# A change to a kernel

A Trainium2 kernel in raw Bass. Each change is traced through the code before it is run; then its result is given, and at the end why.

## The inputs

From the reference program:

~~~python
kernel_name = 'mk_gnn_resnorm_d2_gnn_r8_10e588'
~~~

The reference program's inputs, by name, type and shape:

~~~text
x: float32 [2500, 256]
src: int32 [82500]
dst: int32 [82500]
edge_type_8: int32 [82500]
edge_weight1: float32 [82500, 1]
L0_gnn_basis: float32 [2, 8, 256, 256]
L0_gnn_coeff: float32 [2, 8, 8]
L0_gnn_bias: float32 [2, 256]
L1_gnn_W_in: float32 [256, 256]
L1_gnn_b_in: float32 [256]
L1_gnn_W_agg: float32 [3, 256, 256]
L1_gnn_W_self: float32 [3, 256, 256]
L1_gnn_b_hid: float32 [3, 256]
L1_gnn_W_out: float32 [256, 256]
L1_gnn_b_out: float32 [256]
~~~

## The kernel

This version passes the check below. Parts that the changes do not touch are left out, as marked.

~~~python
from contextlib import ExitStack
import concourse.bass as bass
from concourse import mybir
F32 = mybir.dt.float32
BF16 = mybir.dt.bfloat16
F32R = mybir.dt.float32r
U8 = mybir.dt.uint8
F16 = mybir.dt.float16
I32 = mybir.dt.int32
ALU = mybir.AluOpType
ACT = mybir.ActivationFunctionType
AX = mybir.AxisListType.X
N = 2500
D = 256
E = 82500
R = 8
T = 645
LASTP = E - (T - 1) * 128
TA = 3
NA = 215
SW = 10
TW = SW * TA
NW = 22
ZC = 144
NB = 320
NS = 8 * NB
JB = 20
PB = 125
CH = 500
NC = 5
NG = 16
NSL = 8
AHEAD = 6
NR = 8
EARLY = 8
SELF = 5
FIRST = 16
WPE = 2
DG = 100
EPS = 1e-5
NCH = 122
TAIL = 12
def edge_rows(t):
    return 128 if t < T - 1 else LASTP
def apply_plan():
    plan = ({}, {})
    for l in range(2):
        for g in range(NW):
            end = min(TW * g + TW, T) - 1
            first, by = (41, 1) if l == 0 and g == 0 else (end + 4, 2) if g < NW - 2 else (end + 3, 1)
            for k in range(10 if l == 0 else 13):
                plan[l].setdefault(first + by * k, []).append((g, k))
    return plan
def adjacency_plan():
    plan, a = {}, 0
    for n in range(2 * T):
        while a < T and n >= 90 + a * 1.5 and not T - 10 <= n < T:
            plan.setdefault(n, []).append(a)
            a += 1
        if n == T - 1:
            while a < 375:
                plan.setdefault("between", []).append(a)
                a += 1
    assert a == T
    return plan
def chores_by(t):
    return min(NCH, sum(1 + (u % 3 == 0) if u < 40 else 1 - u % 2 for u in range(t + 1)))
STEPS = apply_plan()
COUNTS = adjacency_plan()
A_LOADS = [n for n in range(1069, 2 * T) if n % 3 == 0][:JB]
D_SUMS = [n for n in range(1140, 2 * T - 14) if n % 5 == 0][:N // DG]
def take(e, sem, v=1):
    e.wait_ge(sem, v)
    e.sem_clear(sem)
def program(nc, x, ramp, ramp_col, srcT, dstT, etT, wT, large, small, basis, coeff, bias, W_in, b_in, W_agg, W_self,
            b_rows, W_out, b_out, out):
    def dram(name, shape, dt=F32):
        return nc.dram_tensor(name, shape, dt, kind="Internal").ap()
# ... lines 79 to 82 left out
    H = [dram(f"H{i}_", (N, D)) for i in range(4)]
    Adw = Ad.rearrange("d (a b) -> (d a) b", b=NB)
    with ExitStack() as ctx:
        def sb(n, s, d):
            return ctx.enter_context(nc.sbuf_tensor(n, s, d))
        def sem(name):
            return ctx.enter_context(nc.semaphore(name))
        size = {F32: 4, I32: 4, BF16: 2, F16: 2, U8: 1}
        def lay(reg, *items):
            off, got = 0, []
            for shape, dt in items:
                n = 1
                for s in shape:
                    n *= s
                nb = (n * size[dt] + 31) // 32 * 32
                assert off + nb <= reg.shape[1] * 4, (shape, off + nb)
                v = reg[:, off // 4:(off + nb) // 4]
                v = (v if dt == F32 else v.bitcast(dt))[:, 0:n]
                if len(shape) == 2:
                    v = v.rearrange("p (a b) -> p a b", b=shape[1])
                elif len(shape) == 3:
                    v = v.rearrange("p (a b c) -> p a b c", b=shape[1], c=shape[2])
                got.append(v)
                off += nb
            return got
        wts = sb("wts", [128, 8, 2, 256], F32)
        idn = sb("idn", [128, 128], F32)
# ... lines 110 to 135 left out
        flag = sb("flag", [128, 1], I32)
        st = sb("st", [128, 4, 6], F32)
        sm = sb("sm", [128, 4, 4], F32)
        rdeg = sb("rdeg", [128, N], F32)
        hT = sb("hT", [128, 2, N], F32)
        RX = sb("RX", [128, 12800], F32)
        bas0, bas1, W1 = lay(RX, ((8, 2, 256), F32), ((8, 2, 256), F32), ((2, 2048), F32))
        bas = [bas0, bas1]
        A_sb = lay(RX, ((JB, N), U8))[0]
        df, sf, aq, offf, rowf = lay(hT[:, :, :].rearrange("p k n -> p (k n)"), *[((T,), F32)] * 3, ((NA,), F32), ((NB,), F32))
        with ExitStack() as inner:
            RY = inner.enter_context(nc.sbuf_tensor("RY", [128, 20480], F32))
        (Mr, Nr, Aw, Aw8, E2, G, S, Zs, W2, ZA, Ew, Pg, hw, h1w, xw, xT) = lay(
            RY, ((NSL, 128), BF16), ((NSL, NB), BF16), ((4, NB), BF16), ((4, NB), U8), ((2, 128), BF16), ((NG, 256), F32),
            ((NSL, 128), F32), ((2, 256), F32), ((2, 2048), F32), ((2, 16 * ZC), F32), ((2, 128), F32), ((2, 256), F32),
            ((2, 256), F32), ((2, 256), F32), ((2, 256), F32), ((2, 256), F32))
        ZA = ZA.rearrange("p s (q c) -> p s q c", c=ZC)
        diag = [v[:, k, h * 128:(h + 1) * 128] for v in (xw, xT) for k in range(2) for h in range(2)]
        Ar = sb("Ar", [128, NR, CH], F32R)
        hs = sb("hs", [128, JB, 2, 256], F32R)
        agT = sb("agT", [128, 2, 2, CH], F32)
        yb = sb("yb", [128, 4, 256], F32)
        ob = sb("ob", [128, 4, 256], F32)
        x1b = sb("x1b", [128, 4, 256], F32)
        assert EARLY * 512 + NR * CH <= 8512
        bank = [ctx.enter_context(nc.psum_tensor(f"bank{i}", [128, 512], F32)) for i in range(8)]
        s_src, s_dst, s_et, s_wgt, s_base, s_bas0, s_bas1, s_wts = (
            sem("s_" + n) for n in ("src", "dst", "et", "wgt", "base", "bas0", "bas1", "wts"))
        s_iota, s_prep, s_idn, s_zero, s_chk, s_red, s_flag = (
            sem("s_" + n) for n in ("iota", "prep", "idn", "zero", "chk", "red", "flag"))
        s_land = [sem(f"s_land{i}") for i in range(NG)]
        s_sel, s_sum = sem("s_sel"), sem("s_sum")
        s_zs, s_turn, s_za = sem("s_zs"), sem("s_turn"), sem("s_za")
        s_clear, s_carry1, s_prod, s_pg = sem("s_clear"), sem("s_carry1"), sem("s_prod"), sem("s_pg")
        s_hw, s_h1w, s_h1 = sem("s_hw"), sem("s_h1w"), sem("s_h1")
        s_xw = [sem("s_xw0"), sem("s_xw1")]
        s_res, s_bn, s_std, s_rec, s_x1, s_x1d = (sem("s_" + n) for n in ("res", "bn", "std", "rec", "x1", "x1d"))
        s_x1t, s_xT, s_win, s_put = (sem("s_" + n) for n in ("x1t", "xT", "win", "put"))
        s_chore, s_diag, s_w1p, s_w1c = (sem("s_" + n) for n in ("chore", "diag", "w1p", "w1c"))
        s_hot, s_cnt, s_e2, s_carry2, s_aw, s_aw8, s_ad = (sem("s_" + n) for n in ("hot", "cnt", "e2", "carry2", "aw", "aw8", "ad"))
        s_A, s_deg, s_dsum, s_dmax, s_rdeg = (sem("s_" + n) for n in ("A", "deg", "dsum", "dmax", "rdeg"))
        s_node, s_hi, s_lo = sem("s_node"), sem("s_hi"), sem("s_lo")
        s_arA, s_arD, s_agg, s_mean, s_self, s_sum2, s_relu = (
            sem("s_" + n) for n in ("arA", "arD", "agg", "mean", "self", "sum2", "relu"))
        s_x1b = [sem(f"s_x1b{i}") for i in range(4)]
# ... lines 181 to 185 left out
        def sp_setup(e):
            e.dma_start(di[:, :], dstT).then_inc(s_dst, 16)
            e.dma_start(ei[:, :], etT).then_inc(s_et, 16)
            e.dma_start(wgt[:, :], wT).then_inc(s_wgt, 16)
            for i, w in enumerate([W_in, W_agg[0], W_self[0], W_agg[1], W_self[1], W_agg[2], W_self[2], W_out]):
                e.dma_start(wts[:, i, :, :], w.rearrange("(k p) o -> p k o", p=128)).then_inc(s_wts, 16)
            for t_, s_ in ((b1, bias[0:1, :]), (b2, bias[1:2, :]), (bo, b_out)):
                e.dma_start(t_[:, :], s_.to_broadcast([128, 256])).then_inc(s_wts, 16)
            e.dma_start(bT[:, :], b_in).then_inc(s_wts, 16)
        def act_setup(e):
            e.dma_start(si[:, :], srcT).then_inc(s_src, 16)
            e.dma_start(ip[:, :], ramp_col).then_inc(s_iota, 16)
            e.dma_start(rowf, ramp.to_broadcast([128, NB])).then_inc(s_iota, 16)
            e.dma_start(ba2i[:, :], small.to_broadcast([128, NA])).then_inc(s_base, 16)
            e.dma_start(bai[:, :], large.to_broadcast([128, NW])).then_inc(s_base, 16)
            e.dma_start(cf[:, :], coeff.to_broadcast([128, 128])).then_inc(s_bas0, 16)
            e.dma_start(bas0, basis[0].rearrange("b (k p) o -> p b k o", p=128)).then_inc(s_bas0, 16)
            e.dma_start(bas1, basis[1].rearrange("b (k p) o -> p b k o", p=128)).then_inc(s_bas1, 16)
        def rows_of(e, n, table):
            t = n % T
            k = edge_rows(t)
            e.indirect_dma_start(G[0:k, n % NG, :], None, table, bass.IndirectOffsetOnAxis(ap=si[0:k, t:t + 1], axis=0)).then_inc(
                s_land[n % NG], 16)
        def pool_setup(e):
            e.wait_ge(s_src, 16)
            for t in range(FIRST):
                rows_of(e, t, x)
        def dve_setup(e):
            e.memset(eps[:, :], EPS)
            e.memset(zero[:, :], 0.0).then_inc(s_zero, 1)
            e.wait_ge(s_iota, 32)
            e.tensor_scalar(idn[:, :], rowf[:, 0:128], ip[:, 0:1], None, ALU.is_equal).then_inc(s_idn, 1)
            e.tensor_copy(iot[:, :], rowf[:, 0:128])
            e.tensor_copy(iotN[:, :], rowf)
# ... lines 220 to 222 left out
            e.wait_ge(s_prep, 2)
            e.tensor_scalar(ba[:, :], ba[:, :], float(N - 128), None, ALU.min).then_inc(s_prep, 1)
            e.tensor_scalar(ba2[:, :], ba2[:, :], float(N - 16), None, ALU.min).then_inc(s_prep, 1)
            e.wait_ge(s_prep, 4)
            e.memset(ba[:, 0:1], 0.0).then_inc(s_prep, 1)
            e.memset(ba[:, NW - 1:NW], float(N - 128)).then_inc(s_prep, 1)
            e.memset(ba2[:, 0:1], 0.0).then_inc(s_prep, 1)
            e.memset(ba2[:, NA - 1:NA], float(N - 16)).then_inc(s_prep, 1)
            nf = (NW - 1) * SW
            e.wait_ge(s_prep, 8)
            e.tensor_tensor(offf[:, 0:nf].rearrange("p (w t) -> p w t", t=SW), ba2[:, 0:nf].rearrange("p (w t) -> p w t", t=SW),
                            ba[:, 0:NW - 1].unsqueeze(2).to_broadcast([128, NW - 1, SW]), ALU.subtract).then_inc(s_prep, 1)
            e.tensor_scalar(offf[:, nf:NA], ba2[:, nf:NA], ba[:, NW - 1:NW], None, ALU.subtract).then_inc(s_prep, 1)
            e.tensor_tensor(pd1[:, 1:NW], ba[:, 1:NW], ba[:, 0:NW - 1], ALU.subtract).then_inc(s_prep, 1)
            e.tensor_tensor(pd2[:, 1:NA], ba2[:, 1:NA], ba2[:, 0:NA - 1], ALU.subtract).then_inc(s_prep, 1)
            e.wait_ge(s_dst, 16)
            e.tensor_copy(df, di[:, :]).then_inc(s_prep, 1)
            e.wait_ge(s_prep, 13)
            e.tensor_tensor(c1[:, :].rearrange("p (w t) -> p w t", t=TA), df.rearrange("p (w t) -> p w t", t=TA),
                            ba2[:, :].unsqueeze(2).to_broadcast([128, NA, TA]), ALU.subtract).then_inc(s_prep, 1)
            e.tensor_tensor(aq[:, 0:T - 1], df[:, 1:T], df[:, 0:T - 1], ALU.subtract).then_inc(s_prep, 1)
            low = [(offf, 0), (c1[:, :], 0), (pd1[:, 1:NW], 0), (pd2[:, 1:NA], 0), (aq[:, 0:T - 1], 1)]
# ... lines 245 to 263 left out
        def pe_setup(e):
            e.wait_ge(s_idn, 1)
            e.wait_ge(s_chk, 1)
            e.matmul(bank[0][0:1, 0:128], chk[:, 9:10], idn[:, :], start=True, stop=True).then_inc(s_red, 1)
        def row_base(e, ap, top):
            return e.value_load(ap, min_val=0, max_val=top)
        def dve_bases(e):
            e.tensor_copy(bai[:, :], ba[:, :]).then_inc(s_prep, 1)
            e.tensor_copy(off[:, :], offf).then_inc(s_prep, 1)
            e.tensor_scalar(ba2i[:, :], ba2[:, :], 8.0, None, ALU.mult).then_inc(s_prep, 1)
            e.tensor_scalar(pd1[:, 1:NW], pd1[:, 1:NW], -1.0, ip[:, 0:1], ALU.mult, ALU.add).then_inc(s_prep, 1)
            e.tensor_scalar(pd2[:, 1:NA], pd2[:, 1:NA], -8.0, ip[:, 0:1], ALU.mult, ALU.add).then_inc(s_prep, 1)
            e.memset(onef[:, :], 1.0).then_inc(s_prep, 1)
            e.wait_ge(s_prep, 41)
        def pool_fast(e):
            for n in range(FIRST, 2 * T):
                if n >= NG:
                    e.wait_ge(s_sum, n - NG + 1)
                if n == T:
                    e.wait_ge(s_h1, 16 * NW)
                rows_of(e, n, x if n < T else H1)
# ... lines 285 to 315 left out
        def dve_counts(e, a):
            for u in range(0 if a == 0 else a + 2, min(T, a + 3)):
                if u == 0:
                    e.wait_ge(s_chore, 58)
                if u >= NSL:
                    e.wait_ge(s_cnt, u - NSL + 1)
                e.tensor_scalar(Mr[:, u % NSL, :], iotN[:, 0:128], c1[:, u:u + 1], None, ALU.is_equal)
                e.tensor_scalar(Nr[:, u % NSL, :], iotN[:, :], bcol[:, u:u + 1], None, ALU.is_equal).then_inc(s_hot, 1)
            w, i = divmod(a, TA)
            if i == 0 and w > 0:
                if w > 2:
                    e.wait_ge(s_carry2, w - 2)
                e.tensor_scalar(E2[:, w % 2, :], iot[:, :], pd2[:, w:w + 1], None, ALU.is_equal).then_inc(s_e2, 1)
        def dve_degree(e, d):
            if d == 0:
                e.wait_ge(s_A, 16 * JB)
            a = A_sb[0:PB, :, d * DG:(d + 1) * DG].rearrange("p j n -> p n j")
            e.tensor_reduce(rdeg[0:PB, d * DG:(d + 1) * DG], a, AX, ALU.add).then_inc(s_deg, 1)
        def dve_post(e, l, g, k):
            s, gg = g % 2, l * NW + g
            if l == 0 and k == 9:
# ... lines 337 to 340 left out
                e.wait_ge(s_pg, gg + 1)
                e.tensor_tensor(hw[:, s, :], Pg[:, s, :], b1[:, :], ALU.add).then_inc(s_hw, 1)
            if l == 1 and k == 9:
                if g < 2:
# ... lines 345 to 347 left out
                e.wait_ge(s_pg, gg + 1)
                e.tensor_tensor(hw[:, s, :], Pg[:, s, :], b2[:, :], ALU.add).then_inc(s_hw, 1)
                e.wait_ge(s_xw[s], 16 * (g // 2 + 1))
                e.wait_ge(s_hw, gg + 1)
                e.tensor_tensor(hw[:, s, :], hw[:, s, :], xw[:, s, :], ALU.add).then_inc(s_res, 1)
                e.wait_ge(s_res, g + 1)
                e.bn_stats(st[:, s, :], hw[:, s, :]).then_inc(s_bn, 1)
                e.wait_ge(s_bn, 2 * g + 1)
                e.bn_aggr(sm[:, s, 0:2], st[:, s, :]).then_inc(s_bn, 1)
            if l == 1 and k == 10:
# ... lines 358 to 361 left out
                else:
                    e.wait_ge(s_x1d, 16 * (g - 1))
                    e.wait_ge(s_x1t, g - 1)
                e.wait_ge(s_rec, g + 1)
                e.tensor_scalar(h1w[:, s, :], hw[:, s, :], sm[:, s, 0:1], sm[:, s, 3:4], ALU.subtract, ALU.mult).then_inc(s_x1, 1)
        def dve_carry1(e, l, g):
            s, gg = g % 2, l * NW + g
            if gg > 2:
                e.wait_ge(s_prod, gg - 1)
            e.tensor_scalar(Ew[:, s, :], iot[:, :], pd1[:, g:g + 1], None, ALU.is_equal).then_inc(s_carry1, 1)
        def dve_add(e, l, w):
            g, wi = divmod(w, SW)
            wg = l * NA + w
            r = row_base(e, off[0:1, w:w + 1], 127)
            o = ZA[:, g % 2, :, bass.ds(r, 16)]
            if wi == 0:
                e.wait_ge(s_clear, 4 * (l * NW + g + 1))
            else:
                e.wait_ge(s_za, wg)
            e.wait_ge(s_turn, wg + 1)
            e.tensor_tensor(o, o, bank[4 + wg % 2][:, 0:256].rearrange("p (q c) -> p q c", c=16), ALU.add).then_inc(s_za, 1)
        def dve_layer(e, l):
            for t in range(T + (TAIL if l == 0 else 2)):
                n = l * T + t
                for u in range(0 if t == 0 else t + AHEAD - 1, min(T, t + AHEAD)):
                    v = l * T + u
                    if v >= NSL:
                        e.wait_ge(s_sum, v - NSL + 1)
                    if v == 0:
                        e.wait_ge(s_wgt, 16)
                    e.tensor_scalar(S[:, v % NSL, :], iot[:, :], c2[:, u:u + 1], wgt[:, u:u + 1], ALU.is_equal,
                                    ALU.mult).then_inc(s_sel, 1)
                for g, k in STEPS[l].get(t, []):
                    if k == 0 and g > 0:
                        dve_carry1(e, l, g)
                    dve_post(e, l, g, k)
                if t >= 4 and t % TA == 1 and t - 2 < T:
                    dve_add(e, l, (t - 4) // TA)
                if l == 0 and t < T:
                    for i in range(chores_by(t - 1) if t else 0, chores_by(t)):
                        dve_weight(e, i)
                if t < T:
                    for a in COUNTS.get(n, []):
                        dve_counts(e, a)
                    if n in D_SUMS:
                        dve_degree(e, D_SUMS.index(n))
        def act_diag(e, m_):
            if m_ == 0:
                e.wait_ge(s_idn, 1)
                e.wait_ge(s_bas0, 32)
            if m_ >= 8:
                e.wait_ge(s_w1p, m_ - 7)
            e.activation(diag[m_ % 8], idn[:, :], ACT.Copy, scale=cf[:, m_:m_ + 1]).then_inc(s_diag, 1)
        def act_weight(e, n):
            for m_ in range(0 if n == 0 else n + 6, min(8 * WPE, n + 7)):
                act_diag(e, m_)
            r, b = divmod(n, 8)
            if b == 7:
                e.wait_ge(s_w1p, n + 1)
                e.copy(W1[:, :, r * 256:(r + 1) * 256], bank[6 + r % 2][:, :].rearrange("p (k o) -> p k o", o=256)).then_inc(s_w1c, 1)
        def act_clear(e, l, g, k):
            gg = l * NW + g
            if gg > 1:
                e.wait_ge(s_prod, gg - 1)
            o = ZA[:, g % 2, 4 * k:4 * k + 4, :].rearrange("p q c -> p (q c)")
            e.copy(o, zero[:, 0:1].to_broadcast([128, 4 * ZC])).then_inc(s_clear, 1)
        def act_counts(e, a):
            w, i = divmod(a, TA)
# ... lines 430 to 432 left out
            if w == 0:
                e.wait_ge(s_cnt, TA)
            else:
                e.wait_ge(s_carry2, w)
            e.copy(Aw[:, w % 4, :], b[:, 0:NB]).then_inc(s_aw, 1)
            if w >= 4:
                e.wait_ge(s_ad, 16 * (w - 3))
            e.copy(Aw8[:, w % 4, :], b[:, 0:NB]).then_inc(s_aw8, 1)
        def post_bank(g):
            return bank[1] if g < NW - 1 else bank[4]
        def act_post(e, l, g, k):
            s, gg = g % 2, l * NW + g
            if k == 7:
                if gg > 1:
                    e.wait_ge(s_hw, gg - 1)
                e.wait_ge(s_prod, gg + 1)
                e.copy(Pg[:, s, :], bank[0][:, 0:256]).then_inc(s_pg, 1)
            if l == 0 and k == 9:
                if g > 1:
                    e.wait_ge(s_h1, 16 * (g - 1))
                e.wait_ge(s_hw, gg + 1)
                e.activation(h1w[:, s, :], hw[:, s, :], ACT.Relu).then_inc(s_h1w, 1)
            if l == 1 and k == 9:
                e.wait_ge(s_bn, 2 * g + 2)
                e.activation(sm[:, s, 2:3], sm[:, s, 1:2], ACT.Sqrt, bias=eps[:, 0:1]).then_inc(s_std, 1)
            if l == 1 and k == 11:
                if g > 1:
                    e.wait_ge(s_win, g - 1)
                e.wait_ge(s_x1t, g + 1)
                e.copy(xT[:, s, :], post_bank(g)[:, 0:256]).then_inc(s_xT, 1)
            if l == 1 and k == 12:
                if g == 0:
                    e.wait_ge(s_chore, 58)
                r = row_base(e, bai[0:1, g:g + 1], N - 128)
                for mo in range(2):
                    if g > 0 and mo == 0:
                        e.wait_ge(s_put, 2 * g)
                    if mo == 0:
                        e.wait_ge(s_win, g + 1)
                    e.activation(hT[:, mo, bass.ds(r, 128)], post_bank(g)[:, 256 + 128 * mo:384 + 128 * mo], ACT.Identity,
                                 bias=bT[:, mo:mo + 1]).then_inc(s_put, 1)
        def act_layer(e, l):
            for t in range(T + (TAIL if l == 0 else 2)):
                n = l * T + t
                if t == 0:
                    if l == 0:
                        e.wait_ge(s_zero, 1)
                    for k in range(4):
                        act_clear(e, l, 0, k)
                if t % TW in (24, 25, 26, 27) and t // TW + 1 < NW and t < T:
                    act_clear(e, l, t // TW + 1, t % TW - 24)
                if t % TA == TA - 1 and t < T:
                    wg = l * NA + t // TA
                    if wg > 1:
                        e.wait_ge(s_turn, wg - 1)
                    e.wait_ge(s_sum, n + 1)
                    e.copy(Zs[:, wg % 2, :], bank[2 + wg % 2][:, 0:256]).then_inc(s_zs, 1)
                for g, k in STEPS[l].get(t, []):
                    act_post(e, l, g, k)
                if l == 0 and t < 8 * WPE:
                    act_weight(e, t)
                if t < T:
                    for a in COUNTS.get(n, []):
                        act_counts(e, a)
                    if n in A_LOADS:
                        j = A_LOADS.index(n)
                        if j == 0:
                            e.wait_ge(s_ad, 16 * NA)
                            e.wait_ge(s_chore, NCH)
                            e.wait_ge(s_w1p, 8 * WPE)
                            e.wait_ge(s_prod, NW)
                        e.dma_start(A_sb[0:PB, j, :], Ad[j * PB:(j + 1) * PB, 0:N]).then_inc(s_A, 16)
        def pe_weight(e, n):
            r, b = divmod(n, 8)
            e.wait_ge(s_diag, n + 1)
            e.matmul(bank[6 + r % 2][:, :], diag[n % 8], bas0[:, b, :, :].rearrange("p k o -> p (k o)"), start=(b == 0),
                     stop=(b == 7)).then_inc(s_w1p, 1)
        def pe_counts(e, a):
# ... lines 511 to 519 left out
            e.matmul(b[:, 0:NB], Mr[0:k, a % NSL, :], Nr[0:k, a % NSL, :], start=(i == 0),
                     stop=(w == 0 and i == TA - 1)).then_inc(s_cnt, 1)
            if i == TA - 1 and w > 0:
                e.wait_ge(s_e2, w)
                e.wait_ge(s_aw, w)
                e.matmul(b[:, 0:NB], E2[:, w % 2, :], Aw[:, (w - 1) % 4, :], start=False, stop=True).then_inc(s_carry2, 1)
        def pe_apply(e, l, g, k):
            W = (W1, W2)[l]
            s, gg = g % 2, l * NW + g
            if k == 0:
                e.wait_ge(s_za, l * NA + min(NA, SW * (g + 1)))
                if l == 0 and g == 0:
                    e.wait_ge(s_chore, 48)
                    e.wait_ge(s_w1c, WPE)
                if l == 1 and g == 0:
                    e.wait_ge(s_chore, NCH)
                if gg > 0:
                    e.wait_ge(s_pg, gg)
            for q in range(2 * k, 2 * k + 2):
                c, r = divmod(q, 8)
                mm = e.matmul(bank[0][:, 0:256], ZA[:, s, q, 0:128], W[:, c, r * 256:(r + 1) * 256], start=(q == 0),
                              stop=(g == 0 and q == 15))
            if k == 7:
                if g > 0:
                    e.wait_ge(s_carry1, l * (NW - 1) + g)
                    mm = e.matmul(bank[0][:, 0:256], Ew[:, s, :], Pg[:, 1 - s, :], start=False, stop=True)
                mm.then_inc(s_prod, 1)
        def pe_post(e, g, k):
            s, tb = g % 2, post_bank(g)
            if k == 11:
                if g == NW - 1:
                    e.wait_ge(s_za, 2 * NA)
                elif g > 0:
                    e.wait_ge(s_put, 2 * g)
                e.wait_ge(s_x1, g + 1)
                for c in range(2):
                    mm = e.transpose(tb[:, c * 128:(c + 1) * 128], h1w[:, s, c * 128:(c + 1) * 128], idn[:, :])
                mm.then_inc(s_x1t, 1)
            if k == 12:
                e.wait_ge(s_xT, g + 1)
                for mo in range(2):
                    for c in range(2):
                        mm = e.matmul(tb[:, 256 + 128 * mo:384 + 128 * mo], wts[:, 0, c, mo * 128:(mo + 1) * 128],
                                      xT[:, s, c * 128:(c + 1) * 128], start=(c == 0), stop=(c == 1))
                mm.then_inc(s_win, 1)
        def pe_turn(e, l, w):
            wg = l * NA + w
            if wg > 1:
                e.wait_ge(s_za, wg - 1)
            else:
                e.wait_ge(s_idn, 1)
            e.wait_ge(s_zs, wg + 1)
            for c in range(2):
                mm = e.transpose(bank[4 + wg % 2][:, c * 128:(c + 1) * 128], Zs[:, wg % 2, c * 128:(c + 1) * 128], idn[:, :])
            mm.then_inc(s_turn, 1)
        def pe_layer(e, l):
            for t in range(T + (TAIL if l == 0 else 2)):
                n = l * T + t
                if t < T:
                    i, wg, k = t % TA, l * NA + t // TA, edge_rows(t)
                    if i == 0 and wg > 1:
                        e.wait_ge(s_zs, wg - 1)
                    e.wait_ge(s_sel, n + 1)
                    e.wait_ge(s_land[n % NG], 16 * (n // NG + 1))
                    e.matmul(bank[2 + wg % 2][:, 0:256], S[0:k, n % NSL, :], G[0:k, n % NG, :], start=(i == 0),
                             stop=(i == TA - 1)).then_inc(s_sum, 1)
                for g, k in STEPS[l].get(t, []):
                    if k < 8:
                        pe_apply(e, l, g, k)
                    elif l == 1:
                        pe_post(e, g, k)
                if t >= 4 and t % TA == 1 and t - 2 < T:
                    pe_turn(e, l, (t - 4) // TA)
                if l == 0 and t < 8 * WPE:
                    pe_weight(e, t)
                if t < T:
                    for a in COUNTS.get(n, []):
                        pe_counts(e, a)
        def sp_store(e, dst, g, src_, s_stored):
            r = row_base(e, bai[0:1, g:g + 1], N - 128)
            if g > 0:
                e.wait_ge(s_stored, 16 * g)
            e.dma_start(dst[bass.ds(r, 128), :], src_).then_inc(s_stored, 16)
        def sp_counts(e, a):
            w, i = divmod(a, TA)
            if i < TA - 1:
                return
            r = row_base(e, ba2i[0:1, w:w + 1], 8 * (N - 16))
            if w > 0:
                e.wait_ge(s_ad, 16 * w)
            e.wait_ge(s_aw8, w + 1)
            e.dma_start(Adw[bass.ds(r, 128), :], Aw8[:, w % 4, :]).then_inc(s_ad, 16)
        def sp_load_x(e, g):
            r = row_base(e, bai[0:1, g:g + 1], N - 128)
            if g > 1:
                e.wait_ge(s_res, g - 1)
            else:
                e.wait_ge(s_w1p, 8 * WPE)
            e.dma_start(xw[:, g % 2, :], x[bass.ds(r, 128), :]).then_inc(s_xw[g % 2], 16)
        def sp_layer(e, l):
            for t in range(T + (TAIL if l == 0 else 2)):
                n = l * T + t
                for g, k in STEPS[l].get(t, []):
                    if l == 0 and k == 9:
                        e.wait_ge(s_h1w, g + 1)
                        sp_store(e, H1, g, h1w[:, g % 2, :], s_h1)
                    if l == 1 and k == 10:
                        sp_post(e, g)
                if t < T:
                    for a in COUNTS.get(n, []):
                        sp_counts(e, a)
        def sp_post(e, g):
            e.wait_ge(s_x1, g + 1)
            sp_store(e, X1, g, h1w[:, g % 2, :], s_x1d)
            if g + 2 < NW:
                sp_load_x(e, g + 2)
        def converted(n):
            if n < NC * JB:
                return s_arA, n + 1
            if n % 2:
                return s_arA, NC * JB + (n - NC * JB + 1) // 2
            return s_arD, (n - NC * JB) // 2 + 1
        def convert(e, n, on_act):
            l, q = divmod(n, NC * JB)
            c, j = divmod(q, JB)
            if (l == 0 or n % 2 == 1) != on_act:
                return
            if n >= NR:
                e.wait_ge(s_agg, n - NR + 1)
            i_, o = A_sb[0:PB, j, c * CH:(c + 1) * CH], Ar[0:PB, n % NR, :]
            if on_act:
                e.copy(o, i_).then_inc(s_arA, 1)
            else:
                e.tensor_copy(o, i_).then_inc(s_arD, 1)
        def converts(l, c, j):
            n = (l * NC + c) * JB + j
            return range(max(NR, n + 6), min(3 * NC * JB, n + 7)) if j else range(0)
        def blocks_at(l, c, j):
            if l == 0 and c == 0:
                return [(0, j + 3)] if EARLY - 3 <= j < JB - 3 else []
            if c == 0:
                return [(l, JB - 4 + (j - 4) // 2)] if j in (4, 6, 8, 10) else []
            return [(l + 1, j - 2)] if l < 2 and c == NC - 1 and 2 <= j < JB - 2 else []
        def pe_node(e, l, j):
            i, b = l * JB + j, bank[6 + j % 2]
            if l == 0:
                e.wait_ge(s_put, 2 * NW if j >= 4 * (NC - 1) else 2 * (NW - 1))
                if j < 2:
                    e.wait_ge(s_aw8, NA)
                else:
                    e.wait_ge(s_lo, i - 1)
# ... lines 671 to 676 left out
            for k in range(2):
                mm = e.matmul(b[0:PB, 0:256], hT[:, k, j * PB:(j + 1) * PB], wts[:, 1 + 2 * l, k, :], start=(k == 0), stop=(k == 1))
            mm.then_inc(s_node, 1)
        def act_node(e, l, j):
            if l > 0:
                e.wait_ge(s_agg, (l * NC - 1) * JB + j + 1)
            elif j == EARLY:
                e.wait_ge(s_prod, 2 * NW)
            e.wait_ge(s_node, l * JB + j + 1)
            e.copy(hs[0:PB, j, 0, :], bank[6 + j % 2][0:PB, 0:256]).then_inc(s_hi, 1)
        def dve_node(e, l, j):
            if l == 0 and j == EARLY:
                e.wait_ge(s_prod, 2 * NW)
            e.wait_ge(s_hi, l * JB + j + 1)
            e.tensor_tensor(hs[0:PB, j, 1, :], bank[6 + j % 2][0:PB, 0:256], hs[0:PB, j, 0, :].bitcast(F32),
                            ALU.subtract).then_inc(s_lo, 1)
        def pe_degree(e, c):
            rc = rdeg[:, c * CH:(c + 1) * CH]
            if c == 0:
                e.wait_ge(s_deg, N // DG)
                e.wait_ge(s_lo, JB)
            else:
                e.wait_ge(s_dmax, c)
            e.matmul(bank[6][:, 0:CH], onef[0:PB, :], rc[0:PB, :], start=True, stop=True).then_inc(s_dsum, 1)
        def dve_reciprocal(e, c):
            rc = rdeg[:, c * CH:(c + 1) * CH]
            e.wait_ge(s_dsum, c + 1)
            e.tensor_scalar(rc, bank[6][:, 0:CH], 1.0, None, ALU.max).then_inc(s_dmax, 1)
            e.wait_ge(s_dmax, c + 1)
            e.reciprocal(rc, rc).then_inc(s_rdeg, 1)
        def degree_at(l, c, j):
            if l > 0:
                return None
            return 0 if c == 0 and j == 18 else c if c > 0 and j == 1 else None
        def pe_aggregate(e, l, c, j):
            n, i = (l * NC + c) * JB + j, l * NC + c
            bs = (2 * (i % 2), 2 * (i % 2) + 1)
            if j == 0:
                if i == 0:
                    e.wait_ge(s_pg, 2 * NW)
                    e.wait_ge(s_put, 2 * (NW - 1))
                elif i == 1:
                    e.wait_ge(s_zs, 2 * NA)
                else:
                    e.wait_ge(s_mean, 2 * (i - 1))
            e.wait_ge(*converted(n))
            e.wait_ge(s_lo, l * JB + j + 1)
            for mo in range(2):
                for q in range(2):
                    mm = e.matmul(bank[bs[mo]][:, 0:CH], hs[0:PB, j, q, mo * 128:(mo + 1) * 128], Ar[0:PB, n % NR, :],
                                  start=(j == 0 and q == 0), stop=(j == JB - 1 and q == 1))
            mm.then_inc(s_agg, 1)
        def pe_self(e, l, c):
            i = l * NC + c
            if i == 0:
                e.wait_ge(s_za, 2 * NA)
            else:
                e.wait_ge(s_sum2, 2 * i)
# ... lines 735 to 738 left out
            for mo in range(2):
                for k in range(2):
                    mm = e.matmul(bank[4 + mo][:, 0:CH], wts[:, 2 + 2 * l, k, mo * 128:(mo + 1) * 128],
                                  hT[:, k, c * CH:(c + 1) * CH], start=(k == 0), stop=(k == 1))
            mm.then_inc(s_self, 1)
        def dve_mean(e, l, c):
            i, s = l * NC + c, (l * NC + c) % 2
# ... lines 746 to 756 left out
                e.tensor_tensor(agT[:, s, mo, :], bank[4 + mo][:, 0:CH], agT[:, s, mo, :], ALU.add).then_inc(s_sum2, 1)
        def act_combine(e, l, c):
            i, s = l * NC + c, (l * NC + c) % 2
            for mo in range(2):
                e.wait_ge(s_sum2, 2 * i + mo + 1)
                e.activation(hT[:, mo, c * CH:(c + 1) * CH], agT[:, s, mo, :], ACT.Relu,
                             bias=bT[:, 2 + 2 * l + mo:3 + 2 * l + mo]).then_inc(s_relu, 1)
        def out_bank(j):
            return bank[(6, 7, 2, 3)[j % 4] if j >= JB - 4 else 6 + j % 2]
        def sp_load_x1(e, j):
            if j == 0:
                e.wait_ge(s_x1d, 16 * NW)
                e.wait_ge(s_x1t, NW)
            if j >= 4:
                e.wait_ge(s_y, j - 3)
            e.dma_start(x1b[0:PB, j % 4, :], X1[j * PB:(j + 1) * PB, :]).then_inc(s_x1b[j % 4], 16)
        def dve_bias(e, j):
            e.wait_ge(s_x1b[j % 4], 16 * (j // 4 + 1))
            e.tensor_tensor(x1b[0:PB, j % 4, :], x1b[0:PB, j % 4, :], bo[0:PB, :], ALU.add).then_inc(s_bias, 1)
        def pe_output(e, j):
            if j < 2:
                e.wait_ge(s_lo, 3 * JB)
            elif j < JB - 2:
                e.wait_ge(s_y, j - 1)
            else:
                e.wait_ge(s_mean, 2 * (2 * NC + 4))
            e.wait_ge(s_relu, 2 * (2 * NC + j // 4 + 1))
            for k in range(2):
                mm = e.matmul(out_bank(j)[0:PB, 0:256], hT[:, k, j * PB:(j + 1) * PB], wts[:, 7, k, :], start=(k == 0), stop=(k == 1))
            mm.then_inc(s_out, 1)
        def dve_output(e, j):
            s = j % 4
# ... lines 789 to 800 left out
        def act_output(e, j):
            s = j % 4
            e.wait_ge(s_bn, 2 * (NW + j) + 2)
            e.activation(sm[0:PB, s, 2:3], sm[0:PB, s, 1:2], ACT.Sqrt, bias=eps[0:PB, 0:1]).then_inc(s_std, 1)
        def dve_output_end(e, j):
            s = j % 4
            e.wait_ge(s_std, NW + j + 1)
            e.reciprocal(sm[0:PB, s, 3:4], sm[0:PB, s, 2:3]).then_inc(s_rec, 1)
            if j >= 4:
                e.wait_ge(s_od[s], 16 * (j // 4))
            e.wait_ge(s_rec, NW + j + 1)
            e.tensor_scalar(ob[0:PB, s, :], yb[0:PB, s, :], sm[0:PB, s, 0:1], sm[0:PB, s, 3:4], ALU.subtract,
                            ALU.mult).then_inc(s_o, 1)
        def sp_output(e, j):
            e.wait_ge(s_o, j + 1)
            e.dma_start(out[j * PB:(j + 1) * PB, :], ob[0:PB, j % 4, :]).then_inc(s_od[j % 4], 16)
        def out_at(l, c, j):
            i = j - 8
            if l < 2 or c == 0 or i < 0:
                return None, None
            return (4 * (c - 1) + i // 3 if i % 3 == 0 and i < 12 else None), (4 * (c - 1) + i // 3 if i % 3 == 2 else None)
# ... lines 822 to 834 left out
                        if degree_at(l, c, j) is not None:
                            pe_degree(e, c)
                        if j == SELF:
                            pe_self(e, l, c)
                        begun, _ = out_at(l, c, j)
                        if begun is not None:
                            pe_output(e, begun)
                        pe_aggregate(e, l, c, j)
            for j in range(JB - 4, JB):
                pe_output(e, j)
        def act_mean_layers(e):
            last = NW - 1
            e.wait_ge(s_turn, 2 * NA)
            e.wait_ge(s_ad, 16 * NA)
            e.wait_ge(s_A, 16 * JB)
            for n in range(NR):
                convert(e, n, True)
            act_post(e, 1, last, 7)
            for j in range(4):
                act_node(e, 0, j)
            act_post(e, 1, last, 9)
            for j in range(4, EARLY):
                act_node(e, 0, j)
            for l in range(3):
                for c in range(NC):
                    for j in range(JB):
                        for n in converts(l, c, j):
                            convert(e, n, True)
                        if l + c > 0 and j == 2:
                            act_combine(e, l if c else l - 1, c - 1 if c else NC - 1)
                        for m, i in blocks_at(l, c, j):
                            act_node(e, m, i)
                        if l == 0 and c == 0 and j in (2, 4):
                            act_post(e, 1, last, 11 if j == 2 else 12)
                        begun, _ = out_at(l, c, j)
                        if begun is not None:
                            act_output(e, begun)
                    for n in converts(l, c, JB):
                        convert(e, n, True)
            act_combine(e, 2, NC - 1)
            for j in range(JB - 4, JB):
                act_output(e, j)
        def dve_mean_layers(e):
            last = NW - 1
            e.wait_ge(s_turn, 2 * NA)
            e.wait_ge(s_ad, 16 * NA)
            dve_carry1(e, 1, last)
            for j in range(4):
                dve_node(e, 0, j)
            dve_post(e, 1, last, 9)
            for j in range(4, EARLY):
                dve_node(e, 0, j)
            dve_post(e, 1, last, 10)
            for l in range(3):
                for c in range(NC):
                    for j in range(JB):
                        for n in converts(l, c, j):
                            convert(e, n, False)
                        for m, i in blocks_at(l, c, j):
                            dve_node(e, m, i)
                        if degree_at(l, c, j) is not None:
                            dve_reciprocal(e, c)
                        if l == 2 and c == 1 and j == 3:
                            dve_bias(e, 0)
                            dve_bias(e, 1)
                        begun, ended = out_at(l, c, j)
                        if begun is not None:
                            dve_output(e, begun)
                            if begun + 2 < JB:
                                dve_bias(e, begun + 2)
                        if ended is not None:
                            dve_output_end(e, ended)
                    dve_mean(e, l, c)
                    for n in converts(l, c, JB):
                        convert(e, n, False)
            for j in range(JB - 4, JB):
                dve_output(e, j)
                if j + 2 < JB:
                    dve_bias(e, j + 2)
                if j > JB - 4:
                    dve_output_end(e, j - 1)
            dve_output_end(e, JB - 1)
        def sp_mean_layers(e):
            sp_post(e, NW - 1)
            for j in range(4):
                sp_load_x1(e, j)
            for j in range(JB):
                if j + 4 < JB:
                    sp_load_x1(e, j + 4)
                sp_output(e, j)
            for s in range(4):
                e.wait_ge(s_od[s], 16 * (JB // 4))
# ... lines 927 to 933 left out
        def block(ap, k):
            return ap[bass.ds(k * PB, PB), :]
        def settle(e, ins):
            ins.then_inc(k_own, 1)
            e.wait_ge(k_own, 1)
            e.sem_clear(k_own)
        def dve_sums(e, index, key, weight):
            settle(e, e.memset(acc, 0.0))
            with e.Fori(0, T) as t:
                settle(e, e.tensor_copy(ix, index[:, bass.ds(t, 1)]))
                settle(e, e.tensor_copy(dw[:, 0:1], key[:, bass.ds(t, 1)]))
                settle(e, e.tensor_copy(dw[:, 1:2], weight[:, bass.ds(t, 1)]))
                settle(e, e.tensor_tensor(dw[:, 0:1], dw[:, 0:1], base, ALU.subtract))
                e.tensor_scalar(vS, iot[:, :], dw[:, 0:1], dw[:, 1:2], ALU.is_equal, ALU.mult).then_inc(k_ix, 1)
                take(e, k_prod)
                settle(e, e.tensor_tensor(acc[:, 0:256], acc[:, 0:256], bank[0][:, 0:256], ALU.add))
                settle(e, e.tensor_tensor(acc[:, 256:257], acc[:, 256:257], bank[1][:, 0:1], ALU.add))
        def pool_sums(e, table):
            with e.Fori(0, T) as t:
                take(e, k_ix)
                e.indirect_dma_start(vG, None, table, bass.IndirectOffsetOnAxis(ap=ix, axis=0)).then_inc(k_gather, 16)
                e.drain().then_inc(k_rows, 1)
            e.dma_reset(range(k_gather.num, k_gather.num + 1))
            e.sem_clear(k_gather)
        def pe_sums(e):
            with e.Fori(0, T) as t:
                take(e, k_rows)
                e.matmul(bank[0][:, 0:256], vS, vG, start=True, stop=True)
                e.matmul(bank[1][:, 0:1], vS, vone, start=True, stop=True).then_inc(k_prod, 1)
        def pe_turned(e, src_):
            for k in range(2):
                mm = e.transpose(bank[2][:, k * 128:k * 128 + PB], src_[0:PB, k * 128:(k + 1) * 128], idn[0:PB, 0:PB])
            mm.then_inc(k_tr, 1)
        def act_turned(e, dst_):
            take(e, k_tr)
            e.copy(dst_[:, :, 0:PB], bank[2][:, 0:256].rearrange("p (k n) -> p k n", n=128)[:, :, 0:PB]).then_inc(k_ht, 1)
        def pe_product(e, pairs, cols, done):
            last = 2 * len(pairs) - 1
            for i, (h_, w_) in enumerate(pairs):
                for k in range(2):
                    mm = e.matmul(bank[3][0:PB, 0:cols], h_[:, k, 0:PB], w_[:, k, :], start=(i + k == 0), stop=(2 * i + k == last))
            mm.then_inc(done, 1)
        def pe_row(e, W):
            for c in range(4):
                take(e, k_ht if c == 0 else k_cp)
                pe_product(e, [(vh, W[:, :, c * 512:(c + 1) * 512])], 512, k_mm)
        def act_row(e):
            for c in range(4):
                take(e, k_mm)
                e.copy(vrow[0:PB, c * 512:(c + 1) * 512], bank[3][0:PB, :]).then_inc(k_cp if c < 3 else k_row, 1)
        def sp_put(e, dst_, src_, done):
            e.dma_start(dst_, src_).then_inc(k_st, 16)
            take(e, k_st, 16)
            e.sem_inc(done, 1)
        def dve_norm(e, y, o):
            settle(e, e.bn_stats(st[0:PB, 0, :], y[0:PB, :]))
            e.bn_aggr(sm[0:PB, 0, 0:2], st[0:PB, 0, :]).then_inc(k_bn, 1)
            take(e, k_sq)
            settle(e, e.reciprocal(sm[0:PB, 0, 3:4], sm[0:PB, 0, 2:3]))
            e.tensor_scalar(o[0:PB, :], y[0:PB, :], sm[0:PB, 0, 0:1], sm[0:PB, 0, 3:4], ALU.subtract, ALU.mult).then_inc(k_row, 1)
        def act_norm(e):
            take(e, k_bn)
            e.activation(sm[0:PB, 0, 2:3], sm[0:PB, 0, 1:2], ACT.Sqrt, bias=eps[0:PB, 0:1]).then_inc(k_sq, 1)
# ... lines 997 to 1068 left out
        def pool_general(e):
            for table in (T1g, T2g, H[0], H[1], H[2]):
                with e.Fori(0, JB) as k:
                    pool_sums(e, table)
# ... lines 1073 to 1149 left out
        def fits(e):
            e.wait_ge(s_flag, 1)
            return e.value_load(flag[0:1, 0:1], min_val=0, max_val=1)
        @block_.tensor
        def _(e):
            pe_setup(e)
            with e.If(fits(e)):
                pe_layer(e, 0)
                for a in COUNTS["between"]:
                    pe_counts(e, a)
                pe_layer(e, 1)
                pe_mean_layers(e)
            with e.Else():
                pe_general(e)
        @block_.scalar
        def _(e):
            act_setup(e)
            with e.If(fits(e)):
                act_layer(e, 0)
                for a in COUNTS["between"]:
                    act_counts(e, a)
                act_layer(e, 1)
                act_mean_layers(e)
            with e.Else():
                act_general(e)
        @block_.vector
        def _(e):
            dve_setup(e)
            with e.If(fits(e)):
                dve_bases(e)
                dve_layer(e, 0)
                for a in COUNTS["between"]:
                    dve_counts(e, a)
                dve_layer(e, 1)
                dve_mean_layers(e)
            with e.Else():
                dve_general(e)
        @block_.gpsimd
        def _(e):
            pool_setup(e)
            with e.If(fits(e)):
                pool_fast(e)
            with e.Else():
                pool_general(e)
# ... lines 1194 to 1207 left out
def kernel(x, src, dst, edge_type_8, edge_weight1, L0_gnn_basis, L0_gnn_coeff, L0_gnn_bias, L1_gnn_W_in, L1_gnn_b_in,
# ... lines 1209 to 1213 left out
    def tiles(a, pad):
        a = np.asarray(a).reshape(-1)
        a = np.concatenate([a, np.full(T * 128 - E, pad, a.dtype)])
        return np.ascontiguousarray(a.reshape(T, 128).T)
# ... lines 1218 to 1242 left out
    h = {k: nc.dram_tensor("in_" + k, v.shape, mb.dt.from_np(v.dtype), kind="ExternalInput").ap() for k, v in arrays.items()}
    o = nc.dram_tensor("out", (N, D), mb.dt.float32, kind="ExternalOutput").ap()
# ... lines 1245 to 1249 left out
~~~

## The check

Each version is built for the chip and then run in the instruction-level simulator with its race detector on. The run must end, and the outputs must be finite and agree with the reference within bounds. A version can fail by a data race, a semaphore race, a deadlock, NaN or inf, wrong values, a read of memory that it has not written, or a refusal by the build. The simulator fills memory that was never written with NaN and refuses most reads of bytes that still belong to an earlier tile. The race detector takes semaphore waits and drains, with what follows from them, as order. Queue order serves between TensorE's matmuls and transposes, except in the row-tile case below; on another engine it does not order a compute instruction's write after an earlier compute instruction's read, whatever the distance. It also counts as data races, when nothing orders them, two engines on one PSUM bank and 32-partition quadrant, reads included; two matmuls from different row tiles of one tiling mode into one bank and quadrant; and two Pool instructions in which different Q7 cores both read or both write the same 16 partitions, the cores being counted from each operand's start partition. A wait on an engine's compute instruction covers its earlier compute instructions. Most reads of SBUF or PSUM bytes last written under another tensor's name are refused, padding included.

## Change 1, to the kernel above

~~~diff
--- before.py
+++ after.py
@@ -145,9 +145,9 @@
         df, sf, aq, offf, rowf = lay(hT[:, :, :].rearrange("p k n -> p (k n)"), *[((T,), F32)] * 3, ((NA,), F32), ((NB,), F32))
         with ExitStack() as inner:
             RY = inner.enter_context(nc.sbuf_tensor("RY", [128, 20480], F32))
-        (Mr, Nr, Aw, Aw8, E2, G, S, Zs, W2, ZA, Ew, Pg, hw, h1w, xw, xT) = lay(
+        (Mr, Nr, Aw, Aw8, E2, G, S, W2, ZA, Ew, Pg, hw, h1w, xw, xT) = lay(
             RY, ((NSL, 128), BF16), ((NSL, NB), BF16), ((4, NB), BF16), ((4, NB), U8), ((2, 128), BF16), ((NG, 256), F32),
-            ((NSL, 128), F32), ((2, 256), F32), ((2, 2048), F32), ((2, 16 * ZC), F32), ((2, 128), F32), ((2, 256), F32),
+            ((NSL, 128), F32), ((2, 2048), F32), ((2, 16 * ZC), F32), ((2, 128), F32), ((2, 256), F32),
             ((2, 256), F32), ((2, 256), F32), ((2, 256), F32), ((2, 256), F32))
         ZA = ZA.rearrange("p s (q c) -> p s q c", c=ZC)
         diag = [v[:, k, h * 128:(h + 1) * 128] for v in (xw, xT) for k in range(2) for h in range(2)]
@@ -158,14 +158,17 @@
         ob = sb("ob", [128, 4, 256], F32)
         x1b = sb("x1b", [128, 4, 256], F32)
         assert EARLY * 512 + NR * CH <= 8512
-        bank = [ctx.enter_context(nc.psum_tensor(f"bank{i}", [128, 512], F32)) for i in range(8)]
+        pair = [ctx.enter_context(nc.psum_tensor(f"pair{i}", [128, 2, 512], F32)) for i in range(2)]
+        bank = [None if i in (2, 3, 4, 5) else ctx.enter_context(nc.psum_tensor(f"bank{i}", [128, 512], F32)) for i in range(8)]
+        for i in range(4):
+            bank[2 + i] = pair[i % 2][:, i // 2, :]
         s_src, s_dst, s_et, s_wgt, s_base, s_bas0, s_bas1, s_wts = (
             sem("s_" + n) for n in ("src", "dst", "et", "wgt", "base", "bas0", "bas1", "wts"))
         s_iota, s_prep, s_idn, s_zero, s_chk, s_red, s_flag = (
             sem("s_" + n) for n in ("iota", "prep", "idn", "zero", "chk", "red", "flag"))
         s_land = [sem(f"s_land{i}") for i in range(NG)]
         s_sel, s_sum = sem("s_sel"), sem("s_sum")
-        s_zs, s_turn, s_za = sem("s_zs"), sem("s_turn"), sem("s_za")
+        s_za = sem("s_za")
         s_clear, s_carry1, s_prod, s_pg = sem("s_clear"), sem("s_carry1"), sem("s_prod"), sem("s_pg")
         s_hw, s_h1w, s_h1 = sem("s_hw"), sem("s_h1w"), sem("s_h1")
         s_xw = [sem("s_xw0"), sem("s_xw1")]
@@ -373,13 +376,13 @@
             g, wi = divmod(w, SW)
             wg = l * NA + w
             r = row_base(e, off[0:1, w:w + 1], 127)
-            o = ZA[:, g % 2, :, bass.ds(r, 16)]
+            o = ZA[:, g % 2, :, bass.ds(r, 16)].rearrange("p (a b) c -> p a b c", a=2)
             if wi == 0:
                 e.wait_ge(s_clear, 4 * (l * NW + g + 1))
             else:
                 e.wait_ge(s_za, wg)
-            e.wait_ge(s_turn, wg + 1)
-            e.tensor_tensor(o, o, bank[4 + wg % 2][:, 0:256].rearrange("p (q c) -> p q c", c=16), ALU.add).then_inc(s_za, 1)
+            e.wait_ge(s_sum, l * T + min(T, TA * w + TA))
+            e.tensor_tensor(o, o, pair[wg % 2][:, :, 0:128].rearrange("p a (b c) -> p a b c", c=16), ALU.add).then_inc(s_za, 1)
         def dve_layer(e, l):
             for t in range(T + (TAIL if l == 0 else 2)):
                 n = l * T + t
@@ -481,12 +484,6 @@
                         act_clear(e, l, 0, k)
                 if t % TW in (24, 25, 26, 27) and t // TW + 1 < NW and t < T:
                     act_clear(e, l, t // TW + 1, t % TW - 24)
-                if t % TA == TA - 1 and t < T:
-                    wg = l * NA + t // TA
-                    if wg > 1:
-                        e.wait_ge(s_turn, wg - 1)
-                    e.wait_ge(s_sum, n + 1)
-                    e.copy(Zs[:, wg % 2, :], bank[2 + wg % 2][:, 0:256]).then_inc(s_zs, 1)
                 for g, k in STEPS[l].get(t, []):
                     act_post(e, l, g, k)
                 if l == 0 and t < 8 * WPE:
@@ -562,34 +559,26 @@
                         mm = e.matmul(tb[:, 256 + 128 * mo:384 + 128 * mo], wts[:, 0, c, mo * 128:(mo + 1) * 128],
                                       xT[:, s, c * 128:(c + 1) * 128], start=(c == 0), stop=(c == 1))
                 mm.then_inc(s_win, 1)
-        def pe_turn(e, l, w):
-            wg = l * NA + w
-            if wg > 1:
+        def pe_sums_of(e, l, t):
+            n, i, wg, k = l * T + t, t % TA, l * NA + t // TA, edge_rows(t)
+            if i == 0 and wg > 1:
                 e.wait_ge(s_za, wg - 1)
-            else:
-                e.wait_ge(s_idn, 1)
-            e.wait_ge(s_zs, wg + 1)
+            e.wait_ge(s_sel, n + 1)
+            e.wait_ge(s_land[n % NG], 16 * (n // NG + 1))
             for c in range(2):
-                mm = e.transpose(bank[4 + wg % 2][:, c * 128:(c + 1) * 128], Zs[:, wg % 2, c * 128:(c + 1) * 128], idn[:, :])
-            mm.then_inc(s_turn, 1)
+                mm = e.matmul(bank[2 + 2 * c + wg % 2][:, 0:128], G[0:k, n % NG, c * 128:(c + 1) * 128], S[0:k, n % NSL, :],
+                              start=(i == 0), stop=(i == TA - 1))
+            mm.then_inc(s_sum, 1)
         def pe_layer(e, l):
             for t in range(T + (TAIL if l == 0 else 2)):
                 n = l * T + t
                 if t < T:
-                    i, wg, k = t % TA, l * NA + t // TA, edge_rows(t)
-                    if i == 0 and wg > 1:
-                        e.wait_ge(s_zs, wg - 1)
-                    e.wait_ge(s_sel, n + 1)
-                    e.wait_ge(s_land[n % NG], 16 * (n // NG + 1))
-                    e.matmul(bank[2 + wg % 2][:, 0:256], S[0:k, n % NSL, :], G[0:k, n % NG, :], start=(i == 0),
-                             stop=(i == TA - 1)).then_inc(s_sum, 1)
+                    pe_sums_of(e, l, t)
                 for g, k in STEPS[l].get(t, []):
                     if k < 8:
                         pe_apply(e, l, g, k)
                     elif l == 1:
                         pe_post(e, g, k)
-                if t >= 4 and t % TA == 1 and t - 2 < T:
-                    pe_turn(e, l, (t - 4) // TA)
                 if l == 0 and t < 8 * WPE:
                     pe_weight(e, t)
                 if t < T:
@@ -716,7 +705,7 @@
                     e.wait_ge(s_pg, 2 * NW)
                     e.wait_ge(s_put, 2 * (NW - 1))
                 elif i == 1:
-                    e.wait_ge(s_zs, 2 * NA)
+                    e.wait_ge(s_za, 2 * NA)
                 else:
                     e.wait_ge(s_mean, 2 * (i - 1))
             e.wait_ge(*converted(n))
@@ -766,7 +755,7 @@
         def sp_load_x1(e, j):
             if j == 0:
                 e.wait_ge(s_x1d, 16 * NW)
-                e.wait_ge(s_x1t, NW)
+                e.wait_ge(s_win, NW)
             if j >= 4:
                 e.wait_ge(s_y, j - 3)
             e.dma_start(x1b[0:PB, j % 4, :], X1[j * PB:(j + 1) * PB, :]).then_inc(s_x1b[j % 4], 16)
@@ -844,7 +833,7 @@
                 pe_output(e, j)
         def act_mean_layers(e):
             last = NW - 1
-            e.wait_ge(s_turn, 2 * NA)
+            e.wait_ge(s_sum, 2 * T)
             e.wait_ge(s_ad, 16 * NA)
             e.wait_ge(s_A, 16 * JB)
             for n in range(NR):
@@ -876,7 +865,7 @@
                 act_output(e, j)
         def dve_mean_layers(e):
             last = NW - 1
-            e.wait_ge(s_turn, 2 * NA)
+            e.wait_ge(s_sum, 2 * T)
             e.wait_ge(s_ad, 16 * NA)
             dve_carry1(e, 1, last)
             for j in range(4):
~~~

### Trace

1. The diff in order.
 - `lay` drops `Zs`, so W2 through xT move down 512 words in RY.
 - PSUM: `pair0` and `pair1` ([128,2,512]) replace banks 2 to 5; `bank[2+i] = pair[i % 2][:, i // 2, :]`.
 - Semaphores `s_zs` and `s_turn` go.
 - `dve_add` waits on `s_sum` and reads both banks of a pair.
 - ACT's Zs copy goes.
 - `pe_turn` becomes `pe_sums_of`: two matmuls per tile, with G stationary.
 - `pe_aggregate` at i=1 waits on `s_za`; `sp_load_x1` waits on `s_win`; both mean-layer entries wait for `s_sum` 2T.

2. RY words, new. Mr 0, Nr 512, Aw 1792, Aw8 2432, E2 2752, G 2880, S 6976, W2 8000, ZA 12096, Ew 16704, Pg 16960, hw 17472, h1w 17984, xw 18496, xT 19008, end 19520. RY is released by `inner`, so the later tensors lie over it: Ar 0–4000, hs 4000–14240, agT to 16240, yb to 17264, ob to 18288, x1b to 19312. The shift therefore changes which tensors overlap.

3. `assert EARLY * 512 + NR * CH <= 8512` gives 8096, which still holds as Python, but 8512 was the old start of W2. It is now 8000. Does early block j=7 overwrite W2 while PE still reads it? hs[7] is 7584–8096. ACT's half (q=0) ends at 7840, below W2. DVE's half is 7840–8096 and covers W2 words 0 to 95, read in the last group's `pe_apply` at q=0. `dve_node` waits on `s_prod` only at `j == EARLY`. However, `dve_mean_layers` runs `dve_post(e, 1, last, 9)` between nodes 3 and 4, and that has `e.wait_ge(s_pg, gg + 1)`, which is 44. ACT raises `s_pg` to 44 after `e.wait_ge(s_prod, gg + 1)`, also 44, on the last matmul of that `pe_apply`. Nodes 4 to 7 on DVE thus follow every W2 read. The stale constant does no harm.

4. Other overlaps. Blocks from j=8 (8096 up) cover W2 and ZA, after `s_prod` 2·NW. agT 14240–16240 lies on ZA; DVE has passed the same wait. yb covers ZA's end, Ew and part of Pg, only in layer 2. ob covers the tail of Pg, hw and part of h1w, after `dve_bias` waited for x1b loads, which follow `s_x1d`.

5. x1b 18288–19312 now covers h1w's tail, xw and xT 19008–19312; before, xT began at 19520 and was clear. Last reader of xT is `pe_post` k=12, raising `s_win`. `sp_load_x1` now has `e.wait_ge(s_win, NW)`, value 22. PE's transposes of h1w precede it (`s_xT` waits on `s_x1t`), so the dropped `s_x1t` wait is implied. xw's final read by DVE precedes `s_x1`, which `sp_post` awaited. Could this wait deadlock? `s_win` 22 needs ACT posts 11 and 12 at j=2 and 4 of layer 0, while x1b is first used at l=2, c=1. SP's store is already issued, so nothing circles. The PE call site is in left-out `pe_mean_layers`.

6. Ar and early hs lie on Mr through S. The old `s_turn` wait implied that PE was finished with G and S. `s_sum` 2T = 1290 is the increment of the last tile's second matmul, which reads both, and PE waited for the gathers. Counting buffers keep `s_ad` 16·NA.

7. The arithmetic. `matmul(bank[2 + 2 * c + wg % 2][:, 0:128], G[...c half], S)` gives G.T @ S, that is feature by slot, exactly what the transpose produced. c=0 goes to `pair[wg%2][:,0]` (bank 2 or 3), c=1 to `pair[wg%2][:,1]` (bank 4 or 5). `dve_add` splits q=16 into a=2, b=8 on ZA, and slot 128 into 8×16; a is the feature half, as q = 8c + r before. Layout agrees.

8. Legality. K is 128, or 68 for the last tile (82500−82432), M=128, N=128, fp32 on both sides. Each half has its own bank, so `start` of one clears no bits of the other, the zero region being one bank by the Trainium skill's PSUM page. The DVE operand has three free dims, [512,2],[16,8],[1,16]; ZA has [1152,2],[144,8],[1,16]. The skill's page on DVE operands calls the tensor_tensor layout three 3-D patterns, and partitions are counted separately. One PSUM input, a read over two banks: the Trainium skill's advanced-details page allows multi-bank reads. PSUM total: 2·2+4 = 8 banks.

9. PSUM order, by hand. wg=0: tiles 0–2 into pair0; DVE at t=4 waits for `s_sum` 3, makes `s_za` 1. wg=1: pair1. wg=2 at PE t=3·2=6 waits `s_za` ≥ 1, the add of wg=0. Middle: wg=100 at t=300 waits 99, the add of w=98 at DVE t=298, needing `s_sum` 297, tiles 0–296. Last: w=214 added at t=646 (646%3=1, 644<645), threshold min(645,645); layer 1 reaches t=646, giving `s_za` 430. Layer 1's wg=215 waits for 214. While DVE reads one pair, PE writes the other.

10. Deadlock? DVE at step t wants PE tile t−2; PE there needs S up to t−2, which DVE builds six ahead, gathers freed by `s_sum`, and counts of earlier steps. Each is looser than the old wait on `pe_turn` at PE step t. `pe_apply` k=0 for g=0, layer 0 is at t=41; the ninth add is at t=31. For g=20, at t=632; add 209 at 631.

11. Reuse of banks 2–5 later. Aggregate i=1 (banks 2, 3) waits `s_za` 430; `pe_self` and the last post (bank 4) wait `s_za` 2·NA. `bank[2]` and `bank[3]` in the general path are APs of pairs, sliced in 2-D as before.

12. Order that went through the removed waits. PE's view of ACT's ZA clears comes through DVE (`s_clear`, then `s_za`); Pg by `s_pg`; W1 by `s_w1c`; xT by `s_xT`, diag by `s_diag`; `idn` by `pe_setup`. ACT's posts have their own waits on `s_prod`, `s_x1t`, `s_bn`. DVE's hw reuse at g follows `s_pg`, hence PE, which had awaited `s_x1` of g−2. No printed line still names `Zs`, `s_zs` or `s_turn`; left-out lines in `dve_post`, `pe_counts`, `pe_node` and others cannot be checked for it.

13. Weighing: no fault follows from the printed lines. The riskiest new access is `dve_node` j=7 writing over W2's first words; `e.wait_ge(s_pg, gg + 1)` in `dve_post` closes it, with `s_win` closing xT second. The version is expected to pass.

Verdict before the run: it passes the check (chance of passing: 88 in 100).

### Result

The version passed the check. It also gave the right result on a Trainium2 chip.

## Why change 1 passed

A near version failed with a data race:

~~~text
RaceCondition: Single-core race (core 0)
WRITE(x1b) without proper synchronization with prior op READ(RY) which is PE instruction #4365, but this WRITE is only synchronized with PE instructions through #4354. The current op is SDMA packets on HWDGE queue of SP (qSPDynamicHW) engines 0,1,2,3,4 (#299 on engine 0).
Prior Instruction I-8965 :  PE Matmult out=[dt.float32@pair0_set+896:[[1024, 128], [1, 128]]] in=[dt.float32@RY_set+19264:[[20480, 128], [1, 128]], dt.float32@wts_set+128:[[4096, 128], [1, 128]]] start_tensor_calc=True stop_tensor_calc=False tile_size=(128, 128) tile_position=(0, 0) 
[cut]
~~~

From that version to this one:

~~~diff
--- before.py
+++ after.py
@@ -756,5 +756,5 @@
             if j == 0:
                 e.wait_ge(s_x1d, 16 * NW)
-                e.wait_ge(s_x1t, NW)
+                e.wait_ge(s_win, NW)
             if j >= 4:
                 e.wait_ge(s_y, j - 3)
~~~

The easiest break is the overlay of x1b on the shifted xT. Dropping `Zs` moves every later view in RY down 512 words, so xT, which began at word 19520, now spans 19008 to 19520. x1b takes 18288 to 19312 and now reaches into it.

The near version's message fits this. Its PE matmul reads RY at 19264, which is xT half s=1, c=0 (19008 + 256). Its `wts` offset 128 and pair0 offset 896 (bank 4 at 512, plus 384) give mo=1 of the last group, g=21. The racing write is an x1b load; slot 3, words 19056 to 19312, covers 19264 to 19312.

With `e.wait_ge(s_x1t, NW)`, SP knew only that PE's transposes had ended, and these come before that matmul. `e.wait_ge(s_win, NW)` is met by the last matmul of k=12, after every read of xT. In the kernel before the change the `s_x1t` wait sufficed because xT lay beyond x1b's end.

The rule, from the check and the message: a write over bytes another engine reads needs a wait that covers that read. The `pair` layout, feature-by-slot sums and `s_sum` waits also hold, as the passing run on simulator and chip shows.

The trace in hindsight. Step 5 decided it: it found x1b newly lying on xT and named `s_win` as the line that orders the load after xT's last reader. The near version's message confirms exactly that pair.

Step 10 has one false count: "the ninth add is at t=31". At t=31, w is 9, so it is the tenth add; `s_za` must reach 10, and the conclusion stands. Step 5 is also wrong that `s_win` 22 needs ACT posts 11 and 12: PE's k=12 waits only on `s_xT`, which post 11 raises, and post 12 itself waits on `s_win`; its finding of no deadlock stands.

Step 13 ranked W2 as riskiest and xT second; the near run shows a race at xT, while removing the W2 protection is not run. Steps 5 and 12 rested partly on left-out lines, the last post's PE call site and possible leftover uses of `Zs`; the pass settles both, and the two-bank DVE operand of step 8.

To carry over. When a view is removed from a packed region that later tensors reuse, recompute every overlap in words, and check that each reuse waits on the last reader of the bytes it now covers, not on an earlier stage of that engine.
